# A change to a kernel

A Trainium2 kernel in raw Bass. Each change is traced through the code before it is run; then its result is given, and at the end why.

## The inputs

From the reference program:

~~~python
kernel_name = 'mk_audio_tower_d2_tok_audfeat4096_r4_3700bc'
~~~

The reference program's inputs, by name, type and shape:

~~~text
x: float32 [16, 64, 2048]
L0_tok_conv_in_w: float32 [128, 64, 7]
L0_tok_dw_w: float32 [128, 1, 5]
L0_tok_dw_b: float32 [128]
L0_tok_pw_w: float32 [128, 128, 1]
L0_tok_gn1_w: float32 [128]
L0_tok_gn1_b: float32 [128]
L0_tok_gn2_w: float32 [128]
L0_tok_gn2_b: float32 [128]
L0_attn_Wq: float32 [4096, 1024]
L0_attn_Wk: float32 [1024, 1024]
L0_attn_Wv: float32 [1024, 1024]
L0_attn_Wo: float32 [1024, 4096]
L0_ffn_route_w: float32 [8, 1024]
L0_ffn_A: float32 [8, 16, 1024]
L0_ffn_Bw: float32 [8, 1024, 16]
L1_ffn_W: float32 [1024, 1024]
L1_ffn_b: float32 [1024]
L1_ffn_Wq: float32 [256, 1024]
L1_ffn_Wk: float32 [256, 1024]
L1_ffn_A: float32 [8, 16, 1024]
L1_ffn_Bm: float32 [8, 1024, 16]
~~~

## The kernel

This version passes the check below. Parts that the changes do not touch are left out, as marked.

~~~python
from contextlib import ExitStack
from dataclasses import dataclass
import concourse.bass as bass
from concourse import mybir
F32 = mybir.dt.float32
F32R = mybir.dt.float32r
I32 = mybir.dt.int32
ALU = mybir.AluOpType
ACT = mybir.ActivationFunctionType
AX = mybir.AxisListType
P = 128
NB = 16
# ... lines 13 to 26 left out
        self.engine, self.sem, self.base, self.n = engine, sem, base, 0
# ... lines 28 to 41 left out
def landing(nc, ctx, name, shape):
    with nc.sbuf_tensor(f"{name}_raw", shape, F32) as raw:
        pass
    return raw, ctx.enter_context(nc.sbuf_tensor(name, shape, F32R))
# ... lines 46 to 53 left out
def after(engine, sem, count):
    if not early(count, 1):
        engine.wait_ge(sem, count + 1)
# ... lines 57 to 85 left out
class QuarterRows:
    LINKS = 3 * QB + 1 + RSQRT_LINKS + 1
    UNITS = 2 * QB
    def __init__(self, nc, ctx, h, ident):
        def sb(n, shape, dt=F32):
            return ctx.enter_context(nc.sbuf_tensor(f"qr_{n}", shape, dt))
        def sem(n):
            return ctx.enter_context(nc.semaphore(f"qr_{n}"))
# ... lines 94 to 102 left out
        self.normed = sem("normed")
        self.turned = sem("turned")
        self.hi_done, self.lo_done = sem("xhi_done"), sem("xlo_done")
        prime(nc, [self.norm, self.normed, self.turned, self.hi_done, self.lo_done])
# ... lines 107 to 120 left out
    def normalize(self, act, qt, b):
# ... lines 122 to 124 left out
        act.activation(self.xn[b % 2][:, :], row(self.h, qt * QB + b), ACT.Identity,
                       bias=self.shift[:, b:b + 1], scale=self.rstd[:, b:b + 1]).then_inc(self.normed, 1)
    def turn(self, pe, qt, banks, *batches):
        for b in batches:
            after(pe, self.normed, qt * QB + b + 1)
            for c in range(2):
                if b > 0:
                    after(pe, self.lo_done, qt * self.UNITS + 2 * b + c - 1)
# ... lines 133 to 142 left out
    def low(self, dve, qt, banks, b):
        for c in range(2):
            after(dve, self.hi_done, qt * self.UNITS + 2 * b + c + 1)
            tiles, cols = slice(c * KT // 2, (c + 1) * KT // 2), slice(b * P, (b + 1) * P)
            dve.tensor_tensor(self.x_lo[:, tiles, cols], banks[:, c, :].rearrange("p (k t) -> p k t", t=P),
                              self.x_hi[:, tiles, cols].bitcast(F32), ALU.subtract).then_inc(self.lo_done, 1)
def conv_stage(nc, h, ident, ones_mean, x, conv_w, dw_w, chan, pw_wT, rows, w_stage):
# ... lines 150 to 155 left out
    with ExitStack() as ctx:
        def sb(name, shape, dt=F32):
            return ctx.enter_context(nc.sbuf_tensor(name, shape, dt))
        def sem(name):
            return ctx.enter_context(nc.semaphore(name))
# ... lines 161 to 442 left out
def attention_stage(nc, h, ident, w_o, rope, rows, w_stage, next_rstd, next_shift):
    ROPED = TILES - 1
    with ExitStack() as ctx:
        def sb(name, shape, dt=F32):
            return ctx.enter_context(nc.sbuf_tensor(name, shape, dt))
        def sem(name):
            return ctx.enter_context(nc.semaphore(name))
        def psum(name):
            return ctx.enter_context(nc.psum_tensor(name, [P, BANK], F32))
# ... lines 452 to 488 left out
        out_mm, added = sem("at_out_mm"), sem("at_added")
        prime(nc, [whi_done, wlo_done, wohi_done, wolo_done, ahead,
                   proj_done, roped, vT_done, rope_mul, v_turned, vhi_done, vlo_done, sc_done, top_done, ntop_done,
                   exp_done, rtotal_done, probs_done, pT_mm, phi_done, plo_done, ov_mm, ohi_done, olo_done, out_mm, added])
# ... lines 493 to 529 left out
        with nc.Block() as block:
# ... lines 531 to 558 left out
            def _(act):
# ... lines 560 to 564 left out
                def split_o(s, r):
                    act.wait_ge(o_staged[r % 2], (s * (HEADS // 2) + r // 2 + 1) * 16)
                    if r == 0:
                        after(act, out_mm, s * QB)
# ... lines 569 to 582 left out
                def o_split(n):
                    after(act, ov_mm, n + 1)
                    after(act, out_mm, n)
# ... lines 586 to 653 left out
            def _(dve):
# ... lines 655 to 706 left out
                def add(qt, n, b, nxt):
                    after(dve, out_mm, n + 1)
# ... lines 709 to 711 left out
                def step(qt, g, par, att, nxt, turn):
# ... lines 713 to 800 left out
                    if turn_next:
                        after(dve, rows.normed, (qt + 1) * QB)
# ... lines 803 to 811 left out
            def _(pe):
                def project(qt, s, g, j):
                    after(pe, wlo_done, tile_at(s, j) + 1)
                    if j == 0:
                        after(pe, rows.lo_done, (qt + 1) * rows.UNITS)
# ... lines 817 to 850 left out
                def outputs(s, n, b, nxt):
# ... lines 852 to 866 left out
                    last.then_inc(out_mm, 1)
# ... lines 868 to 912 left out
class Weight:
    CHUNK = 1024
    def __init__(self, nc, ctx, name, src, hi=None):
# ... lines 916 to 921 left out
        self.lo_done = ctx.enter_context(nc.semaphore(f"{name}_lo_done"))
# ... lines 923 to 934 left out
    def low(self, e, chunks):
        for c in chunks:
            e.wait_ge(self.hi_done, c + 1)
            cols = self.cols(c)
            e.tensor_tensor(self.lo[:, cols], self.raw[:, cols], self.hi[:, cols].bitcast(F32), ALU.subtract)\
             .then_inc(self.lo_done, 1)
# ... lines 941 to 968 left out
class RowTables:
    def __init__(self, nc, ctx):
        def table(n):
            return ctx.enter_context(nc.sbuf_tensor(f"rt_{n}", [P, NB], F32))
        self.rstd, self.shift, self.gain = table("rstd"), table("shift"), table("gain")
        self.scale, self.bias = table("scale"), table("bias")
class TileStats:
    AFTER = 1 + RSQRT_LINKS + 1
    def __init__(self, nc, ctx, name, h, st=None, ring=NB):
        def sb(n, shape):
            return ctx.enter_context(nc.sbuf_tensor(f"{name}_{n}", shape, F32))
# ... lines 980 to 1009 left out
class MixtureRows:
    LINKS = 3 + RSQRT_LINKS + 1
    def __init__(self, nc, ctx, h, ident, shared, tp, rstd, shift):
        def sem(n):
            return ctx.enter_context(nc.semaphore(f"mx_{n}"))
# ... lines 1015 to 1022 left out
        self.norm, self.normed, self.turned, self.hi_done = sem("norm"), sem("normed"), sem("turned"), sem("xhi_done")
        self.sems = [self.norm, self.normed, self.turned, self.hi_done]
# ... lines 1025 to 1044 left out
    def normalize(self, act, t):
# ... lines 1046 to 1048 left out
        act.activation(self.xn, self.h[:, t, :], ACT.Identity, bias=self.all_shift[:, t:t + 1],
                       scale=self.all_rstd[:, t:t + 1]).then_inc(self.normed, 1)
    def turn(self, pe, t):
        after(pe, self.normed, t + 1)
# ... lines 1053 to 1084 left out
class Signals:
    def __init__(self, nc, ctx, name):
        def sem(n):
            return ctx.enter_context(nc.semaphore(f"{name}_{n}"))
        self.normed, self.turned, self.hi_done, self.lo_done = (sem(n) for n in ("normed", "turned", "xhi", "xlo"))
        self.q_done, self.ka_done, self.gate, self.exp_done = (sem(n) for n in ("q", "ka", "gate", "exp"))
        self.wh_done, self.wt_mm, self.wthi_done, self.wtlo_done = (sem(n) for n in ("wh", "wt_mm", "wthi", "wtlo"))
        self.out_mm = sem("out_mm")
        self.all = [self.normed, self.turned, self.hi_done, self.lo_done, self.q_done, self.ka_done, self.gate,
                    self.exp_done, self.wh_done, self.wt_mm, self.wthi_done, self.wtlo_done, self.out_mm]
class Final:
    SC = float(DK) ** -0.5
    GATE_LINKS = 6
    def __init__(self, nc, ctx, h, ident, shared, tp, ka, qp, out, w, qka, bm, tables):
        def sem(name):
            return ctx.enter_context(nc.semaphore(f"fn_{name}"))
# ... lines 1101 to 1118 left out
    def normalize(self, act, s, t):
        after(act, s.turned, t)
        act.activation(self.xn, row(self.h, t), ACT.Identity, bias=self.tables.bias[:, bass.ds(t, 1)],
                       scale=self.tables.scale[:, bass.ds(t, 1)]).then_inc(s.normed, 1)
    def turn(self, pe, s, t):
        after(pe, s.normed, t + 1)
        after(pe, s.lo_done, t)
# ... lines 1126 to 1129 left out
    def high(self, act, s, t, par):
        after(act, s.turned, t + 1)
        after(act, s.out_mm, t - 1)
        act.copy(self.x_hi[par], self.tp[:, :, :].rearrange("p a (k t) -> p (a k) t", t=P)).then_inc(s.hi_done, 1)
    def low(self, dve, s, t, par):
        after(dve, s.hi_done, t + 1)
        dve.tensor_tensor(self.x_lo[par], self.tp[:, :, :].rearrange("p a (k t) -> p (a k) t", t=P),
                          self.x_hi[par].bitcast(F32), ALU.subtract).then_inc(s.lo_done, 1)
# ... lines 1138 to 1147 left out
    def queries(self, pe, s, t, par):
        after(pe, s.lo_done, t + 1)
# ... lines 1150 to 1159 left out
    def corrections(self, pe, s, t, par):
# ... lines 1161 to 1167 left out
        mm.then_inc(s.out_mm, 1)
# ... lines 1169 to 1205 left out
    def add(self, dve, t, par):
        after(dve, self.sig.out_mm, t + 1)
# ... lines 1208 to 1276 left out
def delay_average(nc, held, ctx, h, ident, f_dram, g_dram, lags, rstd, shift, turn_banks, product_banks):
    def sb(name, shape, dt=F32):
        return ctx.enter_context(nc.sbuf_tensor(name, shape, dt))
# ... lines 1280 to 1292 left out
    S = len(TURNS)
# ... lines 1294 to 1296 left out
        ins().then_inc(done, 1)
    def sync(sp):
        sp.dma_start(fwd[:, :, :].rearrange("p k n -> p (k n)"), f_dram).then_inc(tables, 16)
        sp.dma_start(inv[:, :, :].rearrange("p k n -> p (k n)"), g_dram).then_inc(tables, 16)
        sp.dma_start(lag_row[:, :], lags).then_inc(tables, 16)
    def scalar(act):
        act.wait_ge(cleared, 1)
        with act.Fori(0, NB) as t:
            turn(act, t, "xn", lambda: act.activation(
                xn[:, :], row(h, t), ACT.Identity,
                bias=shift[:, bass.ds(t, 1)], scale=rstd[:, bass.ds(t, 1)]))
            turn(act, t, "xT", lambda: act.copy(xT[:, :, :], tp[:, :, :]))
            turn(act, t, "x_spectrum", lambda: act.copy(xs[:, :, :], mm[:, :, :]))
            turn(act, t, "powerT", lambda: act.copy(xT[:, 0:5, :], tp[:, 0:5, :]))
            turn(act, t, "corr", lambda: act.copy(corr[:, :], mm[:, :, :].rearrange("p a n -> p (a n)")))
            turn(act, t, "exp", lambda: act.activation(
                weights[:, 0:TOP_K], best[:, 0:TOP_K], ACT.Exp, bias=minus[:, :], accum_out=total[:, :]))
            turn(act, t, "wT", lambda: act.copy(xT[:, :, :], tp[:, :, :]))
            turn(act, t, "w_spectrum", lambda: act.copy(ws[:, :, :], mm[:, :, :]))
            turn(act, t, "aT", lambda: act.copy(xT[:, :, :], tp[:, :, :]))
    def vector(dve):
        dve.wait_ge(tables, 48)
        dve.memset(power[:, KT // 2, :], 0.0).then_inc(cleared, 1)
        def product(out, a, b):
            return lambda: dve.tensor_tensor(out, a, b, ALU.mult)
        with dve.Fori(0, NB) as t:
            turn(dve, t, "re2", product(sq[:, 0, :], xs[:, 0, :], xs[:, 0, :]))
            turn(dve, t, "im2", product(sq[:, 1, :], xs[:, 1, :], xs[:, 1, :]))
            turn(dve, t, "power", lambda: dve.tensor_tensor(flat[:, 0:HALF], sq[:, 0, :], sq[:, 1, :], ALU.add))
            turn(dve, t, "power_0", lambda: dve.tensor_copy(flat[:, 0:1], sq[:, 0, 0:1]))
            turn(dve, t, "power_512", lambda: dve.tensor_copy(flat[:, HALF:HALF + 1], sq[:, 1, 0:1]))
            after(dve, done, t * S + TURNS.index("best"))
            dve.memset(dummy[:, :], 0.0)
            dve.max(best[:, :], corr[:, :]).then_inc(done, 1)
            after(dve, done, t * S + TURNS.index("at"))
            dve.memset(dummy[:, :], 0.0)
            dve.max_index(at[:, :], best[:, :], corr[:, :]).then_inc(done, 1)
            turn(dve, t, "at_f", lambda: dve.tensor_copy(at_f[:, :], at[:, :]))
            turn(dve, t, "minus", lambda: dve.tensor_scalar(minus[:, :], best[:, 0:1], -1.0, None, ALU.mult))
            turn(dve, t, "rtotal", lambda: dve.reciprocal(rtotal[:, :], total[:, :]))
            turn(dve, t, "weights", lambda: dve.tensor_scalar(
                weights[:, 0:TOP_K], weights[:, 0:TOP_K], rtotal[:, :], None, ALU.mult))
            for j in range(TOP_K):
                dst = spread if j == 0 else one
                turn(dve, t, "spread_0" if j == 0 else f"one_{j}", lambda: dve.tensor_scalar(
                    dst[:, :], lag_row[:, :], at_f[:, j:j + 1], weights[:, j:j + 1], ALU.is_equal, ALU.mult))
                if j:
                    turn(dve, t, f"spread_{j}", lambda: dve.tensor_tensor(
                        spread[:, :], spread[:, :], one[:, :], ALU.add))
            turn(dve, t, "rr", product(sq[:, 0, :], xs[:, 0, :], ws[:, 0, :]))
            turn(dve, t, "ii", product(sq[:, 1, :], xs[:, 1, :], ws[:, 1, :]))
            turn(dve, t, "re", lambda: dve.tensor_tensor(am[:, 0, :], sq[:, 0, :], sq[:, 1, :], ALU.add))
            turn(dve, t, "ir", product(sq[:, 0, :], xs[:, 1, :], ws[:, 0, :]))
            turn(dve, t, "ri", product(sq[:, 1, :], xs[:, 0, :], ws[:, 1, :]))
            turn(dve, t, "im", lambda: dve.tensor_tensor(am[:, 1, :], sq[:, 0, :], sq[:, 1, :], ALU.subtract))
            turn(dve, t, "re_0", product(am[:, 0, 0:1], xs[:, 0, 0:1], ws[:, 0, 0:1]))
            turn(dve, t, "re_512", product(am[:, 1, 0:1], xs[:, 1, 0:1], ws[:, 1, 0:1]))
            turn(dve, t, "added", lambda: dve.tensor_tensor(
                row(h, t), row(h, t), mm[:, :, :].rearrange("p a n -> p (a n)"), ALU.add))
    def tensor(pe):
        pe.wait_ge(tables, 48)
        def turned(t, name, src, tiles):
            after(pe, done, t * S + TURNS.index(name))
            for k in range(tiles):
                last = pe.transpose(tp[:, k, :], src[:, k * P:(k + 1) * P], ident[:, :])
            last.then_inc(done, 1)
        def transform(t, name, table, tiles):
            after(pe, done, t * S + TURNS.index(name))
            for c in range(2):
                for k in range(tiles):
                    last = pe.matmul(mm[:, c, :], xT[:, k, :], table[:, k, c * BANK:(c + 1) * BANK],
                                     start=(k == 0), stop=(k == tiles - 1))
            last.then_inc(done, 1)
        with pe.Fori(0, NB) as t:
            turned(t, "x_turned", xn, KT)
            transform(t, "x_dft", fwd, KT)
            turned(t, "power_turned", flat, KT // 2 + 1)
            transform(t, "corr_mm", inv, KT // 2 + 1)
            turned(t, "w_turned", spread, KT)
            transform(t, "w_dft", fwd, KT)
# ... lines 1377 to 1383 stand in the diff
    dft_fwd, dft_inv, lag_cos, lags = delay
    w_t, qka_t, bm_t, bias = final
    with ExitStack() as ctx:
        def sb(name, shape, dt=F32):
            return ctx.enter_context(nc.sbuf_tensor(name, shape, dt))
        def sem(name):
            return ctx.enter_context(nc.semaphore(name))
        tp = ctx.enter_context(nc.psum_tensor("ls_tp", [P, 2, BANK], F32))
        pjb = ctx.enter_context(nc.psum_tensor("ls_pj", [P, BANK], F32))
        fp = ctx.enter_context(nc.psum_tensor("ls_fp", [P, BANK], F32))
        out = ctx.enter_context(nc.psum_tensor("ls_out0", [P, 2, BANK], F32))
        ri = ctx.enter_context(nc.psum_tensor("ls_out1", [P, 2, BANK], F32))
        pj, wt = pjb[:, 0:ROUTED], fp[:, 0:P]
        to = RowTables(nc, ctx)
        flag = ctx.enter_context(nc.sbuf_tensor("dl_flag", [1, 1], I32))
        with ExitStack() as lent:
            average = delay_average(nc, ctx, lent, h, ident, dft_fwd, dft_inv, lags, to.rstd, to.shift, tp, out)
            spare = TileStats(nc, lent, "dl", h)
        shared = Shared(nc, ctx)
        w = Weight(nc, ctx, "fn_w", w_t, hi=shared.f32r(0, KT * L))
        qka = Weight(nc, ctx, "fn_qka", qka_t)
        bm = Weight(nc, ctx, "fn_bm", bm_t)
        tables = ScreenTables(nc, ctx, dft_fwd, lag_cos, shared, w.raw)
        fin = Final(nc, ctx, h, ident, shared, tp, pjb, fp, (out, ri), w, qka, bm, to)
        s = fin.sig
        rows = MixtureRows(nc, ctx, h, ident, shared, tp, rstd, shift)
        f_hi, c_hi = tables.f_hi, tables.c_hi
        x_hi = [shared.f32r(at, KT // 2 * QT).rearrange("p (k t) -> p k t", t=QT) for at in (Shared.SX0, Shared.SX1)]
        spectra = shared.f32(Shared.SPECTRA, 3 * BANK).rearrange("p (a n) -> p a n", n=BANK)
        power = shared.f32r(Shared.SPECTRA, 2 * BANK).rearrange("p (a n) -> p a n", n=BANK)
        b, ar = shared.f32(Shared.B, L), shared.f32(Shared.AR, KT * ROUTED)
        folded = [shared.f32(Shared.FOLD + i * HALF, HALF) for i in range(2)]
        wh = shared.f32(Shared.WH, ER)
        wt_sb = [shared.f32(at, P) for at in (Shared.WT0, Shared.WT1)]
        small = shared.f32(Shared.ROUTE, 64)
        logits, best, weight, numbers = (small[:, 8 * n:8 * n + EXPERTS] for n in (0, 1, 3, 4))
        at = small[:, 16:24].bitcast(mybir.dt.uint32)
        atf = small[:, 40:41]
        stats = TileStats(nc, ctx, "ts", h, st=shared.f32(Shared.TILE_ST, GROUP * 12), ring=GROUP)
        most, least, zero_lag, lead = (sb(f"sc_{n}", [P, NB]) for n in ("most", "least", "zero", "lead"))
        bound = sb("sc_bound", [P, 2])
        bound_row = sb("sc_bound_row", [1, 2])
        ar_in, b_in, numbers_in = sem("mx_ar_in"), sem("mx_b_in"), sem("mx_numbers_in")
        pj_done, route = sem("mx_pj_done"), sem("mx_route")
        wh_done, wt_mm, wt_done = sem("mx_wh_done"), sem("mx_wt_mm"), sem("mx_wt_done")
        out_mm, added = sem("mx_out_mm"), sem("mx_added")
        fold_done, turned, hi_done = sem("sc_fold_done"), sem("sc_turned"), sem("sc_hi_done")
        spectrum, squared, powered = sem("sc_spectrum"), sem("sc_squared"), sem("sc_powered")
        corr_mm, topped, leads, bound_mm = sem("sc_corr_mm"), sem("sc_topped"), sem("sc_leads"), sem("sc_bound_mm")
        reloaded, restored, split_hi, split_lo = sem("dl_again"), sem("dl_chain"), sem("dl_high"), sem("dl_low")
        prime(nc, rows.sems + fin.sems + [average.done, pj_done, route, wh_done, wt_mm, wt_done, out_mm, added])
        ROUTE_LINKS = 5
        LAST = NB - 1
        EARLY = 2 * QB
        TABLED = 2 * stats.AFTER + 5
        LEAD_LINKS = 5
        FLAGGED = LEAD_LINKS + 3
        SPLIT = ((qka, range(qka.chunks)), (bm, range(bm.chunks)), (w, range(w.chunks)))
        SPLITS = qka.chunks + bm.chunks + w.chunks
        def units_of(t):
            q, i = divmod(t, QB)
            return [(q - 1, i - 2)] if i >= 2 and q >= 1 else []
        HIGH_AT = {4: (qka, 0), 5: (qka, 1), 6: (qka, 2), 7: (qka, 3), 8: (qka, 4), 9: (bm, 0)}
        def unchanged(e):
            e.wait_ge(leads, FLAGGED)
            return e.value_load(flag[0:1, 0:1], min_val=0, max_val=1)
        with nc.Block() as block:
            @block.sync
            def _(sp):
                sp.dma_start(ar, a_route).then_inc(ar_in, 16)
                sp.dma_start(numbers, experts).then_inc(numbers_in, 16)
                sp.dma_start(b, bw).then_inc(b_in, 16)
                tables.load(sp)
                qka.load(sp)
                bm.load(sp)
                sp.wait_ge(tables.rounded, tables.ROUNDS)
                w.load(sp)
                with sp.If(unchanged(sp) < 1):
                    for c in range(w.chunks):
                        sp.wait_ge(w.landed[c], 16)
                    after(sp, s.out_mm, 1)
                    after(sp, s.normed, 3)
                    after(sp, s.lo_done, 2)
# ... lines 1467 to 1489 left out
            def _(act):
# ... lines 1491 to 1507 left out
                for t in range(NB):
# ... lines 1509 to 1524 left out
                    if t >= 2:
                        after(act, out_mm, t - 1)
# ... lines 1527 to 1532 left out
                after(act, out_mm, NB)
# ... lines 1534 to 1564 left out
            def _(dve):
# ... lines 1566 to 1583 left out
                def add(t):
                    after(dve, out_mm, t + 1)
# ... lines 1586 to 1608 left out
                    stats.normalizer(dve, link, these, lead[:, these], to.scale, to.bias)
                    link(dve.tensor_tensor(to.scale[:, these], to.scale[:, these], gain, ALU.mult))
                    link(dve.tensor_tensor(to.bias[:, these], to.bias[:, these], gain, ALU.mult))
                chain = Links(dve, stats.chain, 0)
                first, second = slice(0, EARLY), slice(EARLY, NB)
                for t in range(NB):
                    route_of(t)
                    if 1 <= t <= GROUP:
                        rows.last_stats(dve, t - 1)
                    if t:
                        add(t - 1)
                        fold(t - 1)
                        stats.take(dve, t - 1)
                    if t >= 3:
                        stats.aggregate(dve, t - 3)
                    if t >= 9 and t % QB == 1:
                        tops(t // QB - 2)
                    if t == EARLY + 3:
                        own(first, chain)
                    if t == EARLY + 4:
                        next_ones(first, chain)
                        assert chain.n == TABLED
                add(LAST)
                fold(LAST)
                fin.low(dve, s, 0, 0)
                tops(QUARTERS - 2)
                stats.take(dve, LAST)
                for t in range(NB - 3, NB):
                    stats.aggregate(dve, t)
                w.low(dve, (0, 1, 2, 3))
                own(second, chain)
                w.low(dve, (4, 5, 6, 7))
                tops(QUARTERS - 1)
                fin.scores(dve, s, 0)
                link = Links(dve, leads, 0)
                dve.wait_ge(topped, QUARTERS)
                link(dve.scalar_tensor_tensor(out=lead[:, :], in0=least[:, :], scalar=-1.0, in1=most[:, :],
                                              op0=ALU.mult, op1=ALU.max))
                link(dve.scalar_tensor_tensor(out=lead[:, :], in0=lead[:, :], scalar=-1.0, in1=zero_lag[:, :],
                                              op0=ALU.mult, op1=ALU.subtract))
                link(dve.tensor_tensor(lead[:, :], lead[:, :], to.rstd[:, :], ALU.mult))
                link(dve.tensor_tensor(lead[:, :], lead[:, :], to.rstd[:, :], ALU.mult))
                dve.tensor_reduce(bound[:, 0:1], lead[:, :], AX.X, ALU.min)
                link(dve.tensor_reduce(bound[:, 1:2], lead[:, :], AX.X, ALU.max))
                LEADS = link.n
                fin.weigh(dve, s, 0)
                fin.low(dve, s, 1, 1)
                dve.wait_ge(bound_mm, 1)
                dve.tensor_reduce(bound_row[:, 0:1], ri[0:1, 0, 0:P], AX.X, ALU.min)
                link(dve.tensor_reduce(bound_row[:, 1:2], ri[0:1, 0, P:2 * P], AX.X, ALU.max))
                link(dve.tensor_scalar(bound_row[:, 1:2], bound_row[:, 1:2], MOST, None, ALU.is_le))
                link(dve.tensor_scalar(flag[:, :], bound_row[:, 0:1], NO_WEIGHT, bound_row[:, 1:2], ALU.is_ge, ALU.mult))
                assert LEADS == LEAD_LINKS
                assert link.n == FLAGGED
                fin.weights_low(dve, s, 0)
                next_ones(second, chain)
                with dve.If(unchanged(dve) < 1):
                    average.vector(dve)
                    after(dve, average.done, average.turns)
                    link = Links(dve, restored, 0)
                    for t in range(NB):
                        spare.take(dve, t, link)
                    for t in range(NB):
                        dve.memset(spare.dummy[:, :], 0.0)
                        link(dve.bn_aggr(spare.mv[:, t, :], spare.of(t)))
                    spare.normalizer(dve, link, slice(0, NB), spare.mv[:, :, 1], to.scale, to.bias)
                    link(dve.memset(to.gain[:, :], 1.0))
                    link(dve.memset(to.shift[:, :], 0.0))
                    assert link.n == 2 * NB + stats.AFTER + 2
                    n = 0
                    for which, chunks in SPLIT:
                        for c in chunks:
                            n += 1
                            dve.wait_ge(split_hi, n)
                            cols = which.cols(c)
                            dve.tensor_tensor(which.lo[:, cols], which.raw[:, cols], which.hi[:, cols].bitcast(F32),
                                              ALU.subtract).then_inc(split_lo, 1)
                    r = fin.again
                    fin.low(dve, r, 0, 0)
                    fin.scores(dve, r, 0)
                    fin.weigh(dve, r, 0)
                    fin.low(dve, r, 1, 1)
                    fin.weights_low(dve, r, 0)
                fin.vector(dve)
            @block.tensor
            def _(pe):
                def outputs(t):
                    after(pe, wt_done, t + 1)
                    after(pe, added, t)
                    for c in range(2):
                        mm = pe.matmul(out[:, c, :], wt_sb[t % 2], b[:, c * BANK:(c + 1) * BANK],
                                       start=True, stop=True)
                    mm.then_inc(out_mm, 1)
                def turn(t):
                    pe.wait_ge(fold_done, t + 1)
                    after(pe, wt_done, min(t + 2, NB))
                    if t == LAST:
                        pe.wait_ge(hi_done, t)
                    for k in range(KT // 2):
                        cols = slice(k * P, (k + 1) * P)
                        last = pe.transpose(fp[:, cols], folded[t % 2][:, cols], ident[:, :])
                    last.then_inc(turned, 1)
                def dft(q, u, banks):
                    pe.wait_ge(hi_done, (q + 1) * QB)
                    if banks is out:
                        after(pe, added, NB)
                    elif q == QUARTERS - 1:
                        pe.wait_ge(topped, q)
                    elif u:
                        pe.wait_ge(squared, q * FT + u)
                    elif q:
                        pe.wait_ge(topped, q)
                    for part in range(2):
                        for k in range(KT // 2):
                            last = pe.matmul(banks[:, part, :], f_hi[:, k, part, u * P:(u + 1) * P], x_hi[q % 2][:, k, :],
                                             start=(k == 0), stop=(k == KT // 2 - 1))
                    last.then_inc(spectrum, 1)
                def correlate(q):
                    pe.wait_ge(powered, (q + 1) * FT)
                    corr = ri[:, :, :].rearrange("p a (b n) -> p (a b) n", n=LAGS)
                    for b in range(QB):
                        for u in range(FT):
                            last = pe.matmul(corr[:, b, :], power[:, u, b * P:(b + 1) * P], c_hi[:, u, :],
                                             start=(u == 0), stop=(u == FT - 1))
                    last.then_inc(corr_mm, 1)
                rows.turn(pe, 0)
                pe.wait_ge(ar_in, 16)
                for t in range(NB):
                    after(pe, rows.hi_done, t + 1)
                    after(pe, wh_done, t)
                    for k in range(KT):
                        mm = pe.matmul(pj, rows.x[t % 2][:, k, :], ar[:, k * ROUTED:(k + 1) * ROUTED],
                                       start=(k == 0), stop=(k == KT - 1))
                    mm.then_inc(pj_done, 1)
                    if t >= 2:
                        turn(t - 2)
                    if t + 1 < NB:
                        rows.turn(pe, t + 1)
                    if t == 1:
                        pe.wait_ge(b_in, 16)
                    if t:
                        outputs(t - 1)
                    if t == QB + 2:
                        pe.wait_ge(tables.rounded, tables.ROUNDS)
                    for q, u in units_of(t):
                        dft(q, u, ri)
                    if t >= 2 * QB and t % QB == 0:
                        correlate(t // QB - 2)
                    after(pe, wh_done, t + 1)
                    after(pe, wt_done, t)
                    if t >= 2:
                        pe.wait_ge(hi_done, t - 1)
                    pe.transpose(wt, wh, ident[:, :]).then_inc(wt_mm, 1)
                fin.turn(pe, s, 0)
                outputs(LAST)
                correlate(QUARTERS - 2)
                turn(LAST - 1)
                turn(LAST)
                dft(QUARTERS - 1, 0, out)
                dft(QUARTERS - 1, 1, ri)
                pe.wait_ge(qka.lo_done, qka.chunks)
                fin.queries(pe, s, 0, 0)
                fin.keys(pe, s, 0, 0)
                fin.turn(pe, s, 1)
                correlate(QUARTERS - 1)
                pe.wait_ge(squared, QUARTERS * FT)
                fin.base(pe, 0, 0, split=w.lo_done)
                fin.base(pe, 0, 1)
                pe.wait_ge(leads, LEAD_LINKS)
                pe.wait_ge(topped, QUARTERS)
                for c in range(2):
                    last = pe.transpose(ri[0:1, 0, c * P:(c + 1) * P], bound[:, c:c + 1], ident[:, :])
                last.then_inc(bound_mm, 1)
                fin.turn_weights(pe, s, 0)
                pe.wait_ge(bm.lo_done, bm.chunks)
                fin.corrections(pe, s, 0, 0)
                with pe.If(unchanged(pe) > 0):
                    fin.tensor(pe)
                with pe.Else():
                    average.tensor(pe)
                    pe.wait_ge(split_lo, SPLITS)
                    r = fin.again
                    fin.turn(pe, r, 0)
                    fin.queries(pe, r, 0, 0)
                    fin.keys(pe, r, 0, 0)
                    fin.turn(pe, r, 1)
                    fin.base(pe, 0, 0)
                    fin.base(pe, 0, 1)
                    fin.turn_weights(pe, r, 0)
                    fin.corrections(pe, r, 0, 0)
                    fin.tensor(pe)
def audio_tower(nc, x, conv_w, dw_w, chan, pw_t, w_qkv, w_o, rope, a_route, bw, experts, dft_fwd, dft_inv,
                lag_cos, lags, w_t, qka_t, bm_t, bias, out):
    with ExitStack() as ctx:
        h = ctx.enter_context(nc.sbuf_tensor("h", [P, NB, L], F32))
        ident = ctx.enter_context(nc.sbuf_tensor("ident", [P, P], F32))
        ones_mean = ctx.enter_context(nc.sbuf_tensor("ones_mean", [P, P], F32))
        setup_constants(nc, ctx, ident, ones_mean)
        rstd, shift = (ctx.enter_context(nc.sbuf_tensor(n, [P, NB], F32)) for n in ("rstd", "shift"))
        with ExitStack() as inner:
            rows = QuarterRows(nc, inner, h, ident)
            w_stage = WeightStage(nc, inner, w_qkv)
            conv_stage(nc, h, ident, ones_mean, x, conv_w, dw_w, chan, pw_t, rows, w_stage)
            attention_stage(nc, h, ident, w_o, rope, rows, w_stage, rstd, shift)
        last_stages(nc, h, ident, rstd, shift, (a_route, bw, experts), (dft_fwd, dft_inv, lag_cos, lags),
                    (w_t, qka_t, bm_t, bias), out)
def _layout(a):
    import numpy as np
    def flat(m):
        return np.ascontiguousarray(m)
    def moving(w):
        return flat(w.reshape(w.shape[0], KT, P).transpose(2, 1, 0).reshape(P, KT * w.shape[0]))
    def head_tiles(w):
        n = w.shape[0] // P
        return w.reshape(n, P, KT, P).transpose(0, 3, 2, 1).reshape(n, P, L)
    def packed(m):
        return flat(m.reshape(-1, P, m.shape[1]).transpose(1, 0, 2).reshape(P, -1).astype(np.float32))
    taps = np.zeros((P, C_IN, 2 * PAIRS), np.float32)
    taps[:, :, :TAPS] = a["L0_tok_conv_in_w"]
    q = head_tiles(a["L0_attn_Wq"]).reshape(KV, HEADS, P, L)
    k, v = (head_tiles(a[f"L0_attn_{n}"])[:, None] for n in ("Wk", "Wv"))
    inv_freq = (1.0 / np.power(np.float32(500000.0), np.arange(0, D, 2, dtype=np.float32) / np.float32(D)))
    angle = np.arange(P, dtype=np.float32)[:, None] * inv_freq.astype(np.float32)[None]
    angle = np.concatenate([angle, angle], 1).astype(np.float64).T
    turn = np.sin(angle)
    turn[D // 2:] *= -1.0
    n = np.arange(L)
    w = 2 * np.pi * (n[:, None] * n[None, :] % L) / L
    cos, sin = np.cos(w), np.sin(w)
    fwd = np.concatenate([cos[:, :HALF], cos[:, HALF:HALF + 1], -sin[:, 1:HALF]], 1)
    twice = np.where(n[:HALF, None] == 0, 1.0, 2.0)
    inv = np.concatenate([cos[:HALF] * twice, cos[HALF:HALF + 1], -2 * sin[1:HALF]], 0) / L
    def all_rows(r):
        return flat(np.broadcast_to(r, (P, r.shape[0])))
    return {
        "x": flat(a["x"]),
        "conv_w": flat(taps.reshape(P, C_IN, PAIRS, 2).transpose(3, 1, 2, 0).reshape(P, PAIRS * P)),
        "dw_w": flat(a["L0_tok_dw_w"].reshape(P, DW)),
        "chan": flat(np.stack([a[f"L0_tok_{m}"] for m in ("dw_b", "gn1_w", "gn1_b", "gn2_w", "gn2_b")], 1)),
        "pw_t": flat(a["L0_tok_pw_w"][:, :, 0].T),
        "w_qkv": flat(np.concatenate([k, v, q], 1)),
        "w_o": flat(a["L0_attn_Wo"].T.reshape(KV, HEADS, D, L)),
        "rope": flat(np.stack([np.cos(angle), turn], 1).astype(np.float32)),
        "a_route": moving(np.concatenate([a["L0_ffn_A"].reshape(ER, L), a["L0_ffn_route_w"]], 0)),
        "bw": flat(a["L0_ffn_Bw"].transpose(0, 2, 1).reshape(ER, L)),
        "experts": all_rows(np.arange(EXPERTS, dtype=np.float32)),
        "dft_fwd": packed(fwd),
        "dft_inv": packed(inv),
        "lag_cos": packed(inv[:HALF, 1:HALF + 1][np.r_[0:HALF:2, 1:HALF:2]]),
        "lags": all_rows(np.arange(L, dtype=np.float32)),
        "w_t": moving(a["L1_ffn_W"]),
        "qka_t": moving(np.concatenate([a["L1_ffn_Wq"], a["L1_ffn_Wk"], a["L1_ffn_A"].reshape(ER, L)], 0)),
        "bm_t": flat(a["L1_ffn_Bm"].transpose(0, 2, 1).reshape(ER, L)),
        "bias": all_rows(a["L1_ffn_b"]),
    }
def kernel(**inputs):
    import numpy as _np
    import concourse.bacc as _bacc
    from concourse import mybir as _mybir
    from concourse.bass_utils import run_bass_kernel_spmd as _run
    nc = _bacc.Bacc("TRN2", target_bir_lowering=False, num_devices=1)
    arrays, args = {}, []
    for name, a in _layout({k: _np.asarray(v) for k, v in inputs.items()}).items():
        arrays[f"in_{name}_dram"] = a
        args.append(nc.dram_tensor(f"in_{name}_dram", a.shape, _mybir.dt.from_np(a.dtype), kind="ExternalInput").ap())
    out = nc.dram_tensor("out_dram", (NB, P, L), _mybir.dt.float32, kind="ExternalOutput").ap()
    audio_tower(nc, *args, out)
    r = _run(nc, [arrays], core_ids=[0])
    return r.results[0]["out_dram"]
~~~

## The check

Each version is built for the chip and then run in the instruction-level simulator with its race detector on. The run must end, and the outputs must be finite and agree with the reference within bounds. A version can fail by a data race, a semaphore race, a deadlock, NaN or inf, wrong values, a read of memory that it has not written, or a refusal by the build. The simulator fills memory that was never written with NaN and refuses most reads of bytes that still belong to an earlier tile. The race detector takes semaphore waits and drains, with what follows from them, as order. Queue order serves between TensorE's matmuls and transposes, except in the row-tile case below; on another engine it does not order a compute instruction's write after an earlier compute instruction's read, whatever the distance. It also counts as data races, when nothing orders them, two engines on one PSUM bank and 32-partition quadrant, reads included; two matmuls from different row tiles of one tiling mode into one bank and quadrant; and two Pool instructions in which different Q7 cores both read or both write the same 16 partitions, the cores being counted from each operand's start partition. A wait on an engine's compute instruction covers its earlier compute instructions. Most reads of SBUF or PSUM bytes last written under another tensor's name are refused, padding included.

## Change 1, to the kernel above

~~~diff
--- before.py
+++ after.py
@@ -1377,7 +1377,7 @@
             turned(t, "a_turned", am[:, :, :].rearrange("p a n -> p (a n)"), KT)
             transform(t, "agg", inv, KT)
     return Average(sync, scalar, vector, tensor, done, NB * S)
-NO_WEIGHT = 150.0
+NO_WEIGHT = 3000.0
 MOST = 4096.0
 def last_stages(nc, h, ident, rstd, shift, mixture, delay, final, out_dram):
     a_route, bw, experts = mixture
~~~

### Trace

1. Single hunk: `NO_WEIGHT = 150.0` becomes `NO_WEIGHT = 3000.0`. It is an immediate in the `tensor_scalar` that writes `flag[:, :]`. No buffer, bank, semaphore, shape or index changes.

2. The flag is `(bound_row[:, 0:1] >= NO_WEIGHT) * (bound_row[:, 1:2] <= MOST)`. The first column is the minimum over all partitions and tiles of `lead`, the second the maximum of `lead`, already turned into 0 or 1. The new immediate is a legal fp32 and 3000 < 4096, so the interval is not empty by form.

3. How large can `lead` be? The chain forms max(-least, most), then its negative minus `zero_lag`, then multiplies by `rstd` twice. `zero_lag`'s writer is left out. For the name to fit, it holds the negated lag-0 value, giving zero lag minus the largest other lag. `inv` carries the `/ L`, so lag 0 of a normalized row is its sum of squares, about L = KT * P = 1024. Noise lags are some tens up to about 150, so `lead` is some hundreds. That meets 150 and cannot meet 3000. The flag becomes 0.

4. The engines that branch on the flag therefore take the other arm: `sp.If(unchanged(sp) < 1)`, `dve.If(unchanged(dve) < 1)`, and `pe.Else()`. Each reads the same flag after `e.wait_ge(leads, FLAGGED)`, with FLAGGED = 5 + 3 = 8, so the engines cannot disagree. ScalarE's arm is left out.

5. Does the slow arm compute the same thing? `average` transforms each row, squares, inverts, takes the top lags, exponentiates `best - best[0]`, normalizes, scatters weights with `is_equal`, transforms, multiplies and adds to `row(h, t)`. With lag 0 some hundreds above the other lags, the other weights are exp of minus some hundreds, which is 0, so weight 1 falls on lag 0 and the aggregate is the row itself. Both arms agree mathematically.
 The packing holds: `re_0` and `re_512` repair column 0 of both halves, where slot 1 column 0 carries the Nyquist cosine; `power_0` and `power_512` do likewise.

6. Do the turns deadlock? Every operation waits for its index on `done` and increments by 1, 16 trips of S. First trip: `cleared` is raised after `tables` reaches 48, three loads of 16. Trip 8 begins at 8*S; the last ends at 16*S, which `after(dve, average.done, average.turns)` awaits. `average.done` is in the `prime` list. The TURNS list itself is left out.

7. Is there a read of stale memory? `average` lives in `lent`, reused by `Shared` and weights. The loads overwrite live weights, so sp first waits `w.landed`, `s.out_mm` 1, `s.normed` 3 and `s.lo_done` 2; out_mm 1 means tile 0's corrections on PE finished, with its earlier reads. VectorE's `power` memset waits `tables`. `flat` spans 640 columns: 0 to 512 are computed, 513 to 639 come from the memset of slot 4, so `power_turned` reads no NaN. `xn`, `xs`, `spread`, `am` are written earlier in their trip.

8. PSUM: `tp` and `out` serve the average. `out` held tile 0's base and corrections; the Else recomputes `fin.base` and `fin.corrections` for tile 0 with `r`. `turn` on `r` starts after `split_lo` reaches SPLITS, which follows the average's last turn through VectorE, so `tp` is free.

9. Same-engine hazards on VectorE: `spare.take` and `bn_aggr` go through `link`; the dummy memset follows each link. The assertion `2 * NB + stats.AFTER + 2` is independent of the threshold. `to.gain` = 1 and `to.shift` = 0 replace the earlier affine, and `to.scale`, `to.bias` are rebuilt from the updated `h`. The low splits wait `split_hi` n for n = 1 to SPLITS, and PE waits the full count.

10. Do counters after the branch match? `fin.vector(dve)` and `fin.tensor(pe)` follow in both arms, and the redone prefix uses `fin.again`, not `s`, so `s` counts are unmoved. The redo of tile 2's normalized row and the reload sit in left-out ScalarE and sync lines.

11. Forecast: the change diverts execution to a complete exact route; no printed line breaks. The riskiest new access is the average's loads over weight bytes, closed by sp's waits on `s.out_mm`, `s.normed` and `s.lo_done`. Remaining risk lies in the unprinted parts of that arm. A pass is expected, slower.

Verdict before the run: it passes the check (chance of passing: 80 in 100).

### Result

The version failed with a data race.

~~~text
PsumBankConflict: PSUM bank conflict (core 0): DVE READ(ls_out0) and the earlier PE WRITE(ls_out0) both use PSUM bank 4, partitions 0-31, and nothing orders them: the earlier instruction is PE instruction #12273 and engine DVE is only synchronized with PE instructions through #12270.
Prior Instruction I-15803 :  PE Matmult out=[dt.float32@ls_out0_set:[[1024, 128], [1, 512]]] in=[dt.float32r@fn_bm_hi_set:[[1024, 128], [1, 512]], dt.float32r@shared_set+15104:[[15232, 128], [1, 128]]] start_tensor_calc=False stop_tensor_calc=True tile_size=(128, 128) tile_position=(0, 0) 
Current Instruction I-13041 : DVE TensorTensor wait:S[fn_biased]>=2 out=[dt.float32@h_set:[[16384, 128], [1, 1024]]] in=[dt.float32@h_set:[[16384, 128], [1, 1024]], dt.float32@ls_out0_set:[[1024, 128], [1, 1024]]] op=AluOpType.add  update:S[fn_added]++1
~~~

## Trying a fix

VectorE reads bank 4 of `ls_out0` in the `TensorTensor` that adds `out` to `h`, while TensorE's matmul #12273, with `fn_bm_hi` as an operand, has no order before it; VectorE's order reaches only #12270. `NO_WEIGHT = 3000.0` makes the flag 0, so `pe.Else()` repeats `fin.corrections(pe, r, 0, 0)`, which raises `r.out_mm`. `add` in `Final` waits on `self.sig.out_mm`, count t + 1. For tile 0 the pass before the branch already met that through `fin.corrections(pe, s, 0, 0)`. VectorE's last redo call, `fin.weights_low(dve, r, 0)`, precedes the repeated corrections, so nothing orders their end before `fin.vector(dve)`. The repair can supply a wait for `r.out_mm`. VectorE's redo arm is the place, because the fast arm raises no `r.out_mm`. Later tiles raise `s.out_mm` afresh.

~~~diff
--- before.py
+++ after.py
@@ -1690,4 +1690,5 @@
                     fin.low(dve, r, 1, 1)
                     fin.weights_low(dve, r, 0)
+                    after(dve, r.out_mm, 1)
                 fin.vector(dve)
             @block.tensor
~~~

The wait covers the last repeated correction and, with it, TensorE's earlier matmuls into both banks of `out`, before tile 0's add. No cycle arises: those corrections need only `weights_low`, already issued, and the finished `bm` splits. `r.out_mm` needs the same priming as `r.hi_done`, which likely comes with `fin.sems`. The remaining risk is another stale `s` count in the slow arm, chiefly in left-out ScalarE or bias lines, or a value error there. Chance of passing: 77 in 100.

The patched version passed the check.

The pass confirms that waiting on `r.out_mm` orders the repeated corrections before tile 0's add; the patched version was not run on a chip. It cures the fault, keeps the raised threshold and leaves the fast arm alone. That the corrections "need only `weights_low`" and the `bm` splits was a guess at left-out lines of `corrections`. That `r.out_mm` is primed was a guess too, since the line that builds `fin.sems` is left out.

## Why change 1 failed

The deciding rule comes from the code: a wait on one signal set that the pass before the branch has already met says nothing about later increments of the other. `corrections` ends in `mm.then_inc(s.out_mm, 1)` on its parameter, while `add` waits on `self.sig`. Before the change the flag was 1, so the `sig` increment came from the very corrections being read.

A chip could be harmed: the Trainium skill's PSUM page says a same-bank, same-quadrant collision raises an error and can return wrong data, and the add could read an incomplete sum.

The trace in hindsight. Step 10 went wrong. It observed that "the redone prefix uses `fin.again`, not `s`, so `s` counts are unmoved" and took that as safety. An unmoved `s` count is what lets the stale wait through. Comparing the printed `after(dve, self.sig.out_mm, t + 1)` in `Final.add` with `fin.corrections(pe, r, 0, 0)` would have shown it.

Step 8 noted that tile 0 is recomputed into `out`, but checked only that `tp` is free and did not ask what orders the reader of `out`. Step 11 consequently named the wrong riskiest access, the table loads, and its claim that "no printed line breaks" was false: the printed wait in `Final.add` no longer orders tile 0's read.

Step 3's conclusion that the flag becomes 0 fits the result, since the race needs the second corrections, though its lag sizes were estimates. Step 9's statement that the dummy memset follows each link is broader than the printed code: the `bn_aggr` loop has `dve.memset(spare.dummy[:, :], 0.0)` before each `link`, none is printed between the links that set `to.gain` and `to.shift`, and the body of `Links` is not printed.

To carry over. When a change sends execution into an arm that redoes work under a second set of semaphores, check each shared consumer after the arm: a wait on the first set may already be met by the discarded pass.
